# First version of a hand-synchronised MLA attention plus MoE-LoRA gate kernel: start phase, two-head pair loop with a shared filler ring in PSUM, residual tail

A Trainium2 kernel in raw Bass, reviewed for correctness before it was run.

## The reference

~~~python
import numpy as np
import jax
import jax.numpy as jnp
def _softmax(x, axis=-1):
    return jax.nn.softmax(x, axis=axis)
def _gelu(x):
    return jax.nn.gelu(x, approximate=True)
def _silu(x):
    return jax.nn.silu(x)
def _sigmoid(x):
    return jax.nn.sigmoid(x)
def _layernorm(x, axis=-1, eps=1e-05):
    m = jnp.mean(x, axis=axis, keepdims=True)
    v = jnp.var(x, axis=axis, keepdims=True)
    return (x - m) / jnp.sqrt(v + eps)
def _scatter_add(tgt, idx, src, axis=0):
    return tgt.at[idx].add(src)
def _segment_sum(src, seg, n):
    return jax.ops.segment_sum(src, seg, n)
kernel_name = 'mk_recurrent_d1_jaxref_r8_0c49fc'
def setup_inputs(seed: int=0):
    np.random.seed(seed)
    _w = jnp.asarray
    def _L0_attn_setup():
        import jax, jax.numpy as jnp
        import numpy as np
        B, S, H = (1, 256, 512)
        NH = 32
        QK_NOPE, QK_ROPE, V_DIM = (128, 64, 128)
        Q_LORA, KV_LORA = (192, 64)
        EPS = 1e-06
        def _rms_norm(x, w):
            return x * jax.lax.rsqrt(jnp.mean(x * x, axis=-1, keepdims=True) + EPS) * w
        def _rope_cos_sin(seqlen, dim):
            freqs = 1.0 / 10000.0 ** (jnp.arange(0, dim, 2, dtype=jnp.float32) / dim)
            t = jnp.arange(seqlen, dtype=jnp.float32)
            ang = jnp.outer(t, freqs)
            return (jnp.cos(ang), jnp.sin(ang))
        def _apply_rope(x, cos, sin):
            x1 = x[..., 0::2]
            x2 = x[..., 1::2]
            r1 = x1 * cos - x2 * sin
            r2 = x1 * sin + x2 * cos
            return jnp.stack([r1, r2], axis=-1).reshape(x.shape)
        key = jax.random.key(seed)
        ks = jax.random.split(key, 7)
        s = 0.02
        return {'x': jax.random.normal(ks[0], (B, S, H), jnp.float32), 'wq_a': jax.random.normal(ks[1], (Q_LORA, H), jnp.float32) * s, 'q_norm_w': jnp.ones((Q_LORA,), jnp.float32), 'wq_b': jax.random.normal(ks[2], (NH * (QK_NOPE + QK_ROPE), Q_LORA), jnp.float32) * s, 'wkv_a': jax.random.normal(ks[3], (KV_LORA + QK_ROPE, H), jnp.float32) * s, 'kv_norm_w': jnp.ones((KV_LORA,), jnp.float32), 'wkv_b': jax.random.normal(ks[4], (NH * (QK_NOPE + V_DIM), KV_LORA), jnp.float32) * s, 'wo': jax.random.normal(ks[5], (H, NH * V_DIM), jnp.float32) * s}
    _L0_attn_in = _L0_attn_setup()
    def _L0_ffn_setup():
        import jax, jax.numpy as jnp
        import numpy as np
        B, S, D, O, E, R = (2, 512, 512, 512, 8, 16)
        TOP_K = 2
        SCALING = 32.0 / 16.0
        key = jax.random.key(seed)
        k = jax.random.split(key, 6)
        x = jax.random.normal(k[0], (B, S, D), dtype=jnp.float32)
        W_base = jax.random.normal(k[1], (O, D), dtype=jnp.float32) * 0.02
        b_base = jax.random.normal(k[2], (O,), dtype=jnp.float32) * 0.02
        W_router = jax.random.normal(k[3], (E, D), dtype=jnp.float32) * 0.01
        lora_A = jax.random.normal(k[4], (E, R, D), dtype=jnp.float32) * (1.0 / np.sqrt(D))
        lora_B = jax.random.normal(k[5], (E, O, R), dtype=jnp.float32) * 0.02
        return {'x': x, 'W_base': W_base, 'b_base': b_base, 'W_router': W_router, 'lora_A': lora_A, 'lora_B': lora_B}
    _L0_ffn_in = _L0_ffn_setup()
    _d = {'L0_attn_x': _L0_attn_in['x'], 'L0_attn_wq_a': _L0_attn_in['wq_a'], 'L0_attn_q_norm_w': _L0_attn_in['q_norm_w'], 'L0_attn_wq_b': _L0_attn_in['wq_b'], 'L0_attn_wkv_a': _L0_attn_in['wkv_a'], 'L0_attn_kv_norm_w': _L0_attn_in['kv_norm_w'], 'L0_attn_wkv_b': _L0_attn_in['wkv_b'], 'L0_attn_wo': _L0_attn_in['wo'], 'L0_ffn_W_base': _L0_ffn_in['W_base'], 'L0_ffn_b_base': _L0_ffn_in['b_base'], 'L0_ffn_W_router': _L0_ffn_in['W_router'], 'L0_ffn_lora_A': _L0_ffn_in['lora_A'], 'L0_ffn_lora_B': _L0_ffn_in['lora_B']}
    _x0 = _d['L0_attn_x']
    _d['L0_attn_x'] = jax.random.normal(jax.random.fold_in(jax.random.key(seed), 1), (2, 512, 512), dtype=_x0.dtype)
    del _x0
    return _d
def reference(L0_attn_x, L0_attn_wq_a, L0_attn_q_norm_w, L0_attn_wq_b, L0_attn_wkv_a, L0_attn_kv_norm_w, L0_attn_wkv_b, L0_attn_wo, L0_ffn_W_base, L0_ffn_b_base, L0_ffn_W_router, L0_ffn_lora_A, L0_ffn_lora_B):
    def _L0_attn_ref(x, wq_a, q_norm_w, wq_b, wkv_a, kv_norm_w, wkv_b, wo):
        import jax, jax.numpy as jnp
        import numpy as np
        B, S, H = (1, 256, 512)
        NH = 32
        QK_NOPE, QK_ROPE, V_DIM = (128, 64, 128)
        Q_LORA, KV_LORA = (192, 64)
        EPS = 1e-06
        def _rms_norm(x, w):
            return x * jax.lax.rsqrt(jnp.mean(x * x, axis=-1, keepdims=True) + EPS) * w
        def _rope_cos_sin(seqlen, dim):
            freqs = 1.0 / 10000.0 ** (jnp.arange(0, dim, 2, dtype=jnp.float32) / dim)
            t = jnp.arange(seqlen, dtype=jnp.float32)
            ang = jnp.outer(t, freqs)
            return (jnp.cos(ang), jnp.sin(ang))
        def _apply_rope(x, cos, sin):
            x1 = x[..., 0::2]
            x2 = x[..., 1::2]
            r1 = x1 * cos - x2 * sin
            r2 = x1 * sin + x2 * cos
            return jnp.stack([r1, r2], axis=-1).reshape(x.shape)
        b, s, _ = x.shape
        cos, sin = _rope_cos_sin(s, QK_ROPE)
        q = _rms_norm(x @ wq_a.T, q_norm_w) @ wq_b.T
        q = q.reshape(b, s, NH, QK_NOPE + QK_ROPE)
        q_nope, q_pe = (q[..., :QK_NOPE], q[..., QK_NOPE:])
        q_pe = _apply_rope(q_pe, cos[None, :, None, :], sin[None, :, None, :])
        kv = x @ wkv_a.T
        kv_c, k_pe = (kv[..., :KV_LORA], kv[..., KV_LORA:])
        k_pe = _apply_rope(k_pe, cos[None, :, :], sin[None, :, :])
        kv_up = _rms_norm(kv_c, kv_norm_w) @ wkv_b.T
        kv_up = kv_up.reshape(b, s, NH, QK_NOPE + V_DIM)
        k_nope, v = (kv_up[..., :QK_NOPE], kv_up[..., QK_NOPE:])
        scale = 1.0 / jnp.sqrt(jnp.float32(QK_NOPE + QK_ROPE))
        scores = (jnp.einsum('bshd,bthd->bhst', q_nope, k_nope) + jnp.einsum('bshd,btd->bhst', q_pe, k_pe)) * scale
        causal = jnp.tril(jnp.ones((s, s), bool))
        scores = jnp.where(causal[None, None], scores, jnp.finfo(scores.dtype).min)
        probs = jax.nn.softmax(scores, axis=-1)
        out = jnp.einsum('bhst,bthd->bshd', probs, v).reshape(b, s, NH * V_DIM)
        return out @ wo.T
    def _L0_ffn_ref(x, W_base, b_base, W_router, lora_A, lora_B):
        import jax, jax.numpy as jnp
        import numpy as np
        B, S, D, O, E, R = (2, 512, 512, 512, 8, 16)
        TOP_K = 2
        SCALING = 32.0 / 16.0
        d = x.shape[-1]
        n_experts = W_router.shape[0]
        xf = x.reshape(-1, d)
        logits = xf @ W_router.T
        probs = jax.nn.softmax(logits, axis=-1)
        topk_p, topk_i = jax.lax.top_k(probs, TOP_K)
        topk_p = topk_p / jnp.sum(topk_p, axis=-1, keepdims=True)
        w = jnp.sum(jax.nn.one_hot(topk_i, n_experts, dtype=xf.dtype) * topk_p[..., None], axis=1)
        h = jnp.einsum('td,erd->ter', xf, lora_A)
        lora_out = jnp.einsum('ter,eor,te->to', h, lora_B, w) * SCALING
        base = x @ W_base.T + b_base
        return base + lora_out.reshape(x.shape[:-1] + (W_base.shape[0],))
    x = L0_attn_x
    xn = _layernorm(x, axis=-1)
    s = _L0_attn_ref(xn, L0_attn_wq_a, L0_attn_q_norm_w, L0_attn_wq_b, L0_attn_wkv_a, L0_attn_kv_norm_w, L0_attn_wkv_b, L0_attn_wo)
    g = _silu(_L0_ffn_ref(xn, L0_ffn_W_base, L0_ffn_b_base, L0_ffn_W_router, L0_ffn_lora_A, L0_ffn_lora_B))
    x = x + s * g
    return x
_drawn_inputs = setup_inputs
def setup_inputs(seed=0):
    import zlib
    import numpy as np
    out = dict(_drawn_inputs(seed))
    spreads = {'L0_attn_q_norm_w': (1.0, 0.6), 'L0_attn_kv_norm_w': (1.0, 0.6)}
    factors = {'L0_attn_wq_a': 8.0,
     'L0_attn_wq_b': 8.0,
     'L0_attn_wkv_a': 5.975,
     'L0_attn_wkv_b': 4.929,
     'L0_attn_wo': 6.521,
     'L0_ffn_W_base': 8.0,
     'L0_ffn_b_base': 26.484,
     'L0_ffn_W_router': 8.0,
     'L0_ffn_lora_A': 8.0,
     'L0_ffn_lora_B': 8.0}
    for name, (base, spread) in spreads.items():
        noise = np.random.default_rng([zlib.crc32(name.encode()), seed]).standard_normal(out[name].shape)
        drawn = base * np.exp(spread * noise) if base else spread * noise
        out[name] = jnp.asarray(drawn.astype(out[name].dtype))
    for name, factor in factors.items():
        out[name] = (out[name] * factor).astype(out[name].dtype)
    return out
~~~

## The kernel

A first version; none has passed the check yet.

The kernel computes layernorm, latent attention with absorbed key weights, the routed LoRA feed-forward gate and the gated residual in one program on five engines with explicit semaphores. Matrices are split into high and low parts (f32r, and f16 for probabilities and latents) so that three fast matmuls reach near-fp32 accuracy. The attention steps run as a software pipeline. Weight absorption, query projection, output merge, output transposes and output projection are slotted between steps as "fillers" that share two PSUM banks in a ring. The six middle iterations run as a hardware loop whose wait values `W` derives from the loop register.

~~~python
import concourse.bass as bass
from concourse import mybir
from contextlib import ExitStack
f32 = mybir.dt.float32
f32r = mybir.dt.float32r
f16 = mybir.dt.float16
bf16 = mybir.dt.bfloat16
u32 = mybir.dt.uint32
ALU = mybir.AluOpType
ACT = mybir.ActivationFunctionType
AX = mybir.AxisListType
P = 128
B, S, D = 2, 512, 512
NT = B * S // P
KD = D // P
NH, NOPE, ROPE, VD = 32, 128, 64, 128
QL, KL = 192, 64
NE, R = 8, 16
EPS_LN, EPS_RMS = 1e-5, 1e-6
LORA_SCALE = 32.0 / 16.0
NQ = S // P
HP = 2
NP = NH // HP
GP = 2
NI = NP // GP
UPI = GP * B * HP
NU = NI * UPI
SPI = UPI * NQ
NN = NU * NQ
OPI = GP * B
NO = NI * OPI
C1 = QL + KL + ROPE + NE * R + NE
cQ, cC, cK, cH, cL = 0, QL, QL + KL, QL + KL + ROPE, QL + KL + ROPE + NE * R
PS = 1024.0
MASKED = -1e37
SWAP = [i ^ 1 for i in range(32)]
wQ = 0
wR = wQ + HP * 256
wK = wR + 2 * HP * ROPE
WAF = wK + HP * KL
wV = 0
wO = wV + HP * KL
WMF = wO + HP * D
def fillers(it, s):
    pair, uu, qt = it * GP + s // 16, (s % 16) // 4, s % 4
    out = []
    if qt == 0 and UPI * it + s // 4 + 2 < NU:
        out.append(("q", UPI * it + s // 4 + 2))
    if uu == 0 and qt == 1 and pair + 1 < NP:
        out.append(("A", pair + 1))
    if s % 8 == 3 and OPI * it + s // 8 >= 1:
        out.append(("OT", OPI * it + s // 8 - 1))
    if s in OUT_STEPS and it >= 1:
        out.append(("out", NT * (it - 1) + OUT_STEPS.index(s)))
    if s in M_STEPS:
        out.append(("M", GP * it + M_STEPS.index(s)))
    return out
OUT_STEPS = [5, 6, 9, 10, 13, 14, 15, 18]
M_STEPS = [22, 26]
START = [("A", 0), ("q", 0), ("q", 1)]
DRAIN = [("OT", NO - 1)] + [("out", NT * (NI - 1) + t) for t in range(NT)]
RING = {}
for _item in START + [i for it in range(NI) for s in range(SPI) for i in fillers(it, s)] + DRAIN:
    RING[_item] = len(RING)
RPI = sum(len(fillers(1, s)) for s in range(SPI))
def W(it, value, rate):
    return value if isinstance(it, int) else it * rate + (value - rate)
def attention_kernel(nc, x, w1, wb, lbt, wp, qw, kvw, bb, cosq, sinq, cosk, sink, identd, maskd, identbd,
                     iotad, out):
    ctx = ExitStack()
    with ctx:
        def sb(name, shape, dt=f32):
            return ctx.enter_context(nc.sbuf_tensor(name, shape, dt))
        def sem(name):
            return ctx.enter_context(nc.semaphore(name))
        bank = [ctx.enter_context(nc.psum_tensor(f"bank{i}", [P, 512], f32)) for i in range(8)]
        sBank, tBank, oBank, rBank = bank[0:2], bank[2:4], bank[4:6], bank[6:8]
        ident = sb("ident", [P, P])
        identb = sb("identb", [P, P], bf16)
        mask = sb("mask", [P, P], bf16)
        CQ = sb("CQ", [P, S])
        SQ = sb("SQ", [P, S])
        CK = sb("CK", [P, NQ, ROPE])
        SK = sb("SK", [P, NQ, ROPE])
        qwb = sb("qwb", [P, QL])
        kvwb = sb("kvwb", [P, KL])
        kvcol = sb("kvcol", [P, 1])
        kvs = sb("kvs", [P, 1])
        bbb = sb("bbb", [P, D])
        iota = sb("iota", [P, NE])
        lbT = sb("lbT", [P, D])
        kTh, kTl = sb("kTh", [P, B * S], f32r), sb("kTl", [P, B * S], f32r)
        ch, cl = sb("ch", [P, NT, KL], f16), sb("cl", [P, NT, KL], f16)
        R1, R2, R3 = (sb(f"R{i}", [P, B * S], f32r) for i in (1, 2, 3))
        gate = sb("gate", [P, NT, D])
        Wbuf = sb("Wbuf", [P, 2 * (WAF + WMF)])
        WA = [Wbuf[:, i * WAF:(i + 1) * WAF] for i in range(2)]
        WM = [Wbuf[:, 2 * WAF + i * WMF:2 * WAF + (i + 1) * WMF] for i in range(2)]
        w1raw = Wbuf[:, 0:KD * C1].rearrange("p (k c) -> p k c", k=KD)
        wbraw = Wbuf[:, KD * D:2 * KD * D].rearrange("p (k c) -> p k c", k=KD)
        QWh = [sb(f"QWh{i}", [P, 2, HP, P], f32r) for i in range(2)]
        QWl = [sb(f"QWl{i}", [P, 2, HP, P], f32r) for i in range(2)]
        q32 = [sb(f"q32_{i}", [P, S]) for i in range(2)]
        qs = [sb(f"qs{i}", [P, S]) for i in range(2)]
        qh = [sb(f"qh{i}", [P, S], f32r) for i in range(4)]
        ql = [sb(f"ql{i}", [P, S], f32r) for i in range(4)]
        nmax = sb("nmax", [P, 8])
        sums = sb("sums", [P, 4, NQ * HP])
        rinv = sb("rinv", [P, 2, NQ * HP])
        s_x = [sem(f"x{t}") for t in range(NT)]
        s_const, s_w1d, s_wbd = sem("constants_loaded"), sem("w1_loaded"), sem("wb_loaded")
        s_wa = [sem(f"query_weights{i}_loaded") for i in range(2)]
        s_wm = [sem(f"merge_weights{i}_loaded") for i in range(2)]
        s_wh, s_wl = sem("weights_high"), sem("weights_low")
        s_dv, s_sq = sem("vector_chain"), sem("sqrt_done")
        s_rms = sem("rms_done")
        s_varq = sem("variance_ready")
        s_xn, s_xt, s_xh, s_xl = sem("xn_ready"), sem("xT_psum"), sem("xT_high"), sem("xT_low")
        s_pr, s_prc, s_ba, s_zb = sem("proj_psum"), sem("proj_copied"), sem("base_psum"), sem("base_added")
        s_ms = sem("mean_squares_ready")
        s_kq, s_qk, s_qkh, s_qkl = sem("kc_qn_ready"), sem("kcqn_psum"), sem("kcqn_high"), sem("kcqn_low")
        s_pool = sem("gpsimd_chain")
        s_ed, s_ex = sem("router_gap_ready"), sem("router_exp")
        s_hw, s_ht, s_htc = sem("lora_hidden_ready"), sem("lora_hiddenT_psum"), sem("lora_hiddenT_copied")
        s_lo, s_z, s_ez, s_g = sem("lora_psum"), sem("z_ready"), sem("exp_z"), sem("gate_ready")
        s_full, s_drained = sem("filler_psum"), sem("filler_drained")
        s_hi = sem("filler_high")
        s_wrh, s_wr = sem("rope_weights_high"), sem("rope_weights_split")
        s_qv, s_qa, s_qh, s_ql = sem("q_sin"), sem("q_roped"), sem("q_high"), sem("q_low")
        s_S, s_max, s_exp = sem("scores"), sem("row_max"), sem("row_exp")
        s_T, s_ph, s_pl = sem("probsT"), sem("probsT_high"), sem("probsT_low")
        s_PV, s_ri, s_o = sem("latent_out"), sem("row_sums_inverted"), sem("latent_out_normed")
        s_acc, s_acc0 = sem("acc_added"), sem("acc_zeroed")
        s_fin, s_fm, s_fx, s_xr, s_out = (sem("attn_out_final"), sem("gated"), sem("residual_added"),
                                          sem("x_reloaded"), sem("stored"))
        def dup(t):
            return t
        def unit_of(n):
            return n // NQ
        start_ctx = ExitStack()
        def st(name, shape, dt=f32):
            return start_ctx.enter_context(nc.sbuf_tensor(name, shape, dt))
        xin = [st(f"xin{i}", [P, D]) for i in range(4)]
        xn = [st(f"xn{i}", [P, D]) for i in range(2)]
        xTh = [st(f"xTh{i}", [P, KD, P], f32r) for i in range(3)]
        xTl = [st(f"xTl{i}", [P, KD, P], f32r) for i in range(3)]
        w1h, w1l = st("w1h", [P, KD, C1], f32r), st("w1l", [P, KD, C1], f32r)
        wbh, wbl = st("wbh", [P, KD, D], f32r), st("wbl", [P, KD, D], f32r)
        pr = st("pr", [P, NT, C1])
        qn = st("qn", [P, NT, 256])
        kc = st("kc", [P, NT, KL + ROPE])
        stats = st("stats", [P, NT, 6])
        mv = st("mv", [P, NT, 2])
        rstd = st("rstd", [P, NT])
        junk = st("junk", [P, QL])
        ms = st("ms", [P, NT, 2])
        cf = st("cf", [P, NT, KL])
        t2 = st("t2", [P, NT, ROPE])
        top = st("top", [P, NT, 8])
        topi = st("topi", [P, NT, 8], u32)
        idx = st("idx", [P, NT, 2])
        gap = st("gap", [P, NT])
        eg = st("eg", [P, NT])
        p12 = st("p12", [P, 2, NT])
        oh = st("oh", [P, 2, NT, NE])
        hw = st("hw", [P, NT, NE * R])
        hwT = st("hwT", [P, NT, P])
        ez = [st(f"ez{i}", [P, D]) for i in range(2)]
        start_ctx.close()
        Pr = [sb(f"probs{i}", [P, S]) for i in range(4)]
        Ph = [sb(f"probsTh{i}", [P, S], f16) for i in range(4)]
        Pl = [sb(f"probsTl{i}", [P, S], f16) for i in range(4)]
        osb = [sb(f"osb{i}", [P, NQ, P]) for i in range(2)]
        OTh, OTl = sb("OTh", [P, GP, B * S], f32r), sb("OTl", [P, GP, B * S], f32r)
        Mh, Ml = sb("Mh", [P, GP, D], f32r), sb("Ml", [P, GP, D], f32r)
        acc = sb("acc", [P, NT, D])
        block = ctx.enter_context(nc.Block())
        x_t = x.rearrange("b (q p) d -> p (b q) d", p=P)
        out_t = out.rearrange("b (q p) d -> p (b q) d", p=P)
        xres = [Wbuf[:, t * D:(t + 1) * D] for t in range(NT)]
        @block.sync
        def _(sp):
            for t in range(NT):
                if t >= 4:
                    sp.wait_ge(s_xn, t - 3)
                sp.dma_start(xin[t % 4][:, :], x_t[:, t, :]).then_inc(s_x[t], 16)
                if t == 1:
                    sp.dma_start(w1raw, w1).then_inc(s_w1d, 16)
                if t == 3:
                    sp.dma_start(wbraw, wb).then_inc(s_wbd, 16)
            def load(it, p, pair, which):
                if which == 0:
                    sp.dma_start(WA[p % 2], wp[pair, :, 0:WAF]).then_inc(s_wa[p % 2], 16)
                else:
                    sp.dma_start(WM[p % 2], wp[pair, :, WAF:WAF + WMF]).then_inc(s_wm[p % 2], 16)
            sp.wait_ge(s_wl, 1)
            load(0, 0, 0, 0)
            load(0, 1, 1, 0)
            sp.wait_ge(s_wl, 2)
            load(0, 0, 0, 1)
            load(0, 1, 1, 1)
            sp.wait_ge(s_drained, RING["A", 0] + 1)
            sp.wait_ge(s_wr, 1)
            load(0, 2, 2, 0)
            def loads(it, k):
                for j in range(GP):
                    p = GP * k + j + 1
                    if p + 2 < NP:
                        nxt = p + 2 if isinstance(it, int) else sp.snap(it * GP + (j + 3))
                        sp.wait_ge(s_drained, W(it, RING["A", p] + 1, RPI))
                        sp.wait_ge(s_wr, W(it, p + 1, GP))
                        load(it, p, nxt, 0)
                for j in range(GP):
                    p = GP * k + j
                    if p + 2 < NP:
                        nxt = p + 2 if isinstance(it, int) else sp.snap(it * GP + (j + 2))
                        sp.wait_ge(s_drained, W(it, RING["M", p] + 1, RPI))
                        load(it, p, nxt, 1)
            loads(0, 0)
            with sp.Fori(1, NI - 2) as i:
                loads(i, 1)
            loads(NI - 2, NI - 2)
            loads(NI - 1, NI - 1)
            sp.wait_ge(s_drained, RING["M", NP - 1] + 1)
            sp.dma_start(Wbuf[:, :].rearrange("p (t d) -> p t d", t=NT), x_t).then_inc(s_xr, 16)
            for t in range(NT):
                sp.wait_ge(s_fx, t + 1)
                sp.dma_start(out_t[:, t, :], acc[:, t, :]).then_inc(s_out, 16)
            sp.wait_ge(s_out, 16 * NT)
        @block.tensor
        def _(pe):
            pe.wait_ge(s_const, 16 * 15)
            three = ((0, 0), (0, 1), (1, 0))
            def x_transposes(t):
                pe.wait_ge(s_xn, t + 1)
                if t >= 2:
                    pe.wait_ge(s_xl, t - 1)
                for k in range(KD):
                    mm = pe.transpose(bank[t % 2][:, k * P:(k + 1) * P], xn[t % 2][:, k * P:(k + 1) * P], ident[:, :])
                mm.then_inc(s_xt, 1)
            def project(t):
                pe.wait_ge(s_xl, t + 1)
                if t == 0:
                    pe.wait_ge(s_wl, 1)
                if t >= 2:
                    pe.wait_ge(s_prc, t - 1)
                n = 0
                for k in range(KD):
                    for a, b in three:
                        mm = pe.matmul(bank[2 + t % 2][:, 0:C1], (xTh, xTl)[a][t % 3][:, k, :],
                                       (w1h, w1l)[b][:, k, :], start=(n == 0), stop=(n == 3 * KD - 1))
                        n += 1
                mm.then_inc(s_pr, 1)
            def base(t):
                if t == 0:
                    pe.wait_ge(s_wl, 2)
                if t >= 2:
                    pe.wait_ge(s_zb, t - 1)
                n = 0
                for k in range(KD):
                    for a, b in three:
                        mm = pe.matmul(bank[4 + t % 2][:, :], (xTh, xTl)[a][t % 3][:, k, :],
                                       (wbh, wbl)[b][:, k, :], start=(n == 0), stop=(n == 3 * KD - 1))
                        n += 1
                mm.then_inc(s_ba, 1)
            x_transposes(0)
            for t in range(NT):
                if t + 1 < NT:
                    x_transposes(t + 1)
                project(t)
                if t >= 1:
                    base(t - 1)
            base(NT - 1)
            def key_query_transposes(t):
                if t % NQ == 0:
                    pe.wait_ge(s_kq, t // NQ + 1)
                if t >= 2:
                    pe.wait_ge(s_qkl, t - 1)
                for j, src in enumerate((kc[:, t, :], qn[:, t, 0:P], qn[:, t, P:2 * P])):
                    mm = pe.transpose(bank[6 + t % 2][:, j * P:(j + 1) * P], src, ident[:, :])
                mm.then_inc(s_qk, 1)
            for t in range(NT):
                key_query_transposes(t)
            def ring_slot(it, item):
                r = RING[item]
                if r == 0:
                    pe.wait_ge(s_qkl, NT)
                if r >= 2:
                    pe.wait_ge(s_drained, W(it, r - 1, RPI))
                return rBank[r % 2]
            def absorb(it, p):
                dst = ring_slot(it, ("A", p))
                pe.wait_ge(s_wa[p % 2], W(it, 16 * (p // 2 + 1), 16 * GP // 2))
                w = WA[p % 2]
                for c in range(2):
                    for h in range(HP):
                        o = (c * HP + h) * KL
                        mm = pe.matmul(dst[:, o:o + KL], w[:, wQ + h * 256 + c * P:wQ + h * 256 + (c + 1) * P],
                                       w[:, wK + h * KL:wK + (h + 1) * KL], start=True, stop=True)
                mm.then_inc(s_full, 1)
            def query(it, u):
                p, b, h = u // 4, (u // 2) % 2, u % 2
                dst = ring_slot(it, ("q", u))
                if u % 4 == 0:
                    pe.wait_ge(s_drained, W(it, RING["A", p] + 1, RPI))
                    pe.wait_ge(s_wr, W(it, p + 1, GP))
                h_, l_ = QWh[p % 2], QWl[p % 2]
                cols = slice(b * S, (b + 1) * S)
                work = ((h_, 0, R1), (h_, 0, R2), (l_, 0, R1), (h_, 1, R3), (l_, 1, R3))
                for n, (w, c, r) in enumerate(work):
                    mm = pe.matmul(dst[:, :], w[:, c, h, :], r[:, cols], start=(n == 0), stop=(n == 4))
                mm.then_inc(s_full, 1)
            def merge(it, p):
                dst = ring_slot(it, ("M", p))
                pe.wait_ge(s_wm[p % 2], W(it, 16 * (p // 2 + 1), 16 * GP // 2))
                w = WM[p % 2]
                for h in range(HP):
                    mm = pe.matmul(dst[h * KL:(h + 1) * KL, :], w[:, wV + h * KL:wV + (h + 1) * KL],
                                   w[:, wO + h * D:wO + (h + 1) * D], start=True, stop=True)
                mm.then_inc(s_full, 1)
            def out_transposes(it, ob):
                dst = ring_slot(it, ("OT", ob))
                pe.wait_ge(s_o, W(it, ob + 1, OPI))
                for q in range(NQ):
                    mm = pe.transpose(dst[:, q * P:(q + 1) * P], osb[ob % 2][:, q, :], ident[:, :])
                mm.then_inc(s_full, 1)
            def out_project(it, ot):
                g, t = ot // NT, ot % NT
                dst = ring_slot(it, ("out", ot))
                if t == 0:
                    pe.wait_ge(s_drained, W(it, RING["OT", OPI * (g + 1) - 1] + 1, RPI))
                n = 0
                for j in range(GP):
                    for a, b in three:
                        mm = pe.matmul(dst[:, :], (OTh, OTl)[a][:, j, t * P:(t + 1) * P], (Mh, Ml)[b][:, j, :],
                                       start=(n == 0), stop=(n == 3 * GP - 1))
                        n += 1
                mm.then_inc(s_full, 1)
            fill = {"A": absorb, "q": query, "M": merge, "OT": out_transposes, "out": out_project}
            def scores(it, n):
                u, qt = unit_of(n), n % NQ
                b = (u // 2) % 2
                if qt == 0:
                    pe.wait_ge(s_ql, W(it, u + 1, UPI))
                w = (qt + 1) * P
                dst = sBank[n % 2]
                for m, (a, k) in enumerate(((qh, kTh), (qh, kTl), (ql, kTh))):
                    pe.matmul(dst[:, 0:w], a[u % 4][:, qt * P:(qt + 1) * P], k[:, b * S:b * S + w],
                              start=(m == 0), stop=False)
                pe.matmul(dst[:, w - P:w], identb[:, :], mask[:, :], start=False, stop=True).then_inc(s_S, 1)
            def transposes(it, n):
                pe.wait_ge(s_exp, W(it, n + 1, SPI))
                if n >= 2:
                    pe.wait_ge(s_pl, W(it, n - 1, SPI))
                for k in range(n % NQ + 1):
                    mm = pe.transpose(tBank[n % 2][:, k * P:(k + 1) * P], Pr[n % 4][:, k * P:(k + 1) * P], ident[:, :])
                mm.then_inc(s_T, 1)
            def times_latents(it, n):
                u, qt = unit_of(n), n % NQ
                b, h, ob = (u // 2) % 2, u % 2, u // 2
                pe.wait_ge(s_pl, W(it, n + 1, SPI))
                if h == 0 and qt == 0 and ob >= 2:
                    pe.wait_ge(s_o, W(it, ob - 1, OPI))
                dst = oBank[ob % 2][:, (qt * HP + h) * KL:(qt * HP + h + 1) * KL]
                m, last = 0, 3 * (qt + 1) - 1
                for k in range(qt + 1):
                    for a, c in ((Ph, ch), (Ph, cl), (Pl, ch)):
                        mm = pe.matmul(dst, a[n % 4][:, k * P:(k + 1) * P], c[:, b * NQ + k, :],
                                       start=(m == 0), stop=(m == last))
                        m += 1
                mm.then_inc(s_PV, 1)
            for kind, i in START:
                fill[kind](0, i)
            for g in range(2):
                pe.wait_ge(s_hw, 1)
                for j in range(4):
                    mm = pe.transpose(bank[g][:, j * P:(j + 1) * P], hw[:, 4 * g + j, :], ident[:, :])
                mm.then_inc(s_ht, 1)
            for t in range(NT):
                pe.wait_ge(s_htc, t // 4 + 1)
                if t == 0:
                    pe.wait_ge(s_prc, NT)
                    pe.wait_ge(s_zb, NT)
                if t >= 4:
                    pe.wait_ge(s_z, t - 3)
                pe.matmul(bank[2 + t % 4][:, :], hwT[:, t, :], lbT[:, :], start=True, stop=True).then_inc(s_lo, 1)
            pe.wait_ge(s_z, NT)
            pe.wait_ge(s_htc, 2)
            def step(it, k, s):
                n = SPI * k + s
                transposes(it, n)
                if n + 2 < NN:
                    scores(it, n + 2)
                for kind, i in fillers(k, s):
                    fill[kind](it, i)
                if n >= 2:
                    times_latents(it, n - 2)
            scores(0, 0)
            scores(0, 1)
            for s in range(SPI):
                step(0, 0, s)
            with pe.Fori(1, NI - 1) as i:
                for s in range(SPI):
                    step(i, 1, s)
            for s in range(SPI):
                step(NI - 1, NI - 1, s)
            times_latents(0, NN - 2)
            times_latents(0, NN - 1)
            for kind, i in DRAIN:
                fill[kind](0, i)
        @block.scalar
        def _(act):
            pairs = ((ident, identd), (identb, identbd), (mask, maskd), (CQ, cosq), (SQ, sinq), (CK, cosk),
                     (SK, sink), (iota, iotad), (lbT, lbt))
            for dst, src in pairs:
                act.dma_start(dst[:], src).then_inc(s_const, 16)
            act.dma_start(qwb[:, :], qw.partition_broadcast(P)).then_inc(s_const, 16)
            act.dma_start(kvwb[:, :], kvw.partition_broadcast(P)).then_inc(s_const, 16)
            act.dma_start(bbb[:, :], bb.partition_broadcast(P)).then_inc(s_const, 16)
            for h in range(HP):
                act.dma_start(kvcol[h * KL:(h + 1) * KL, :], kvw.rearrange("(c a) -> c a", a=1)).then_inc(s_const, 16)
            act.dma_start(junk[:, 0:NE], iotad).then_inc(s_const, 16)
            def high_x(t):
                act.wait_ge(s_xt, t + 1)
                act.activation(xTh[t % 3][:, :, :], bank[t % 2][:, :].rearrange("p (k t) -> p k t", k=KD),
                               ACT.Copy).then_inc(s_xh, 1)
            def copy_projection(t):
                act.wait_ge(s_pr, t + 1)
                act.activation(pr[:, t, :], bank[2 + t % 2][:, 0:C1], ACT.Copy).then_inc(s_prc, 1)
            def root(t):
                act.wait_ge(s_varq, t + 1)
                act.activation(rstd[:, t:t + 1], mv[:, t, 1:2], ACT.Sqrt).then_inc(s_sq, 1)
            root(0)
            act.wait_ge(s_w1d, 16)
            act.activation(w1h[:, :, :], w1raw, ACT.Copy).then_inc(s_wh, 1)
            root(1)
            high_x(0)
            act.wait_ge(s_wbd, 16)
            act.activation(wbh[:, :, :], wbraw, ACT.Copy).then_inc(s_wh, 1)
            for t in range(NT):
                if t + 2 < NT:
                    root(t + 2)
                if t + 1 < NT:
                    high_x(t + 1)
                copy_projection(t)
                if t % NQ == NQ - 1:
                    b = t // NQ
                    act.wait_ge(s_ms, b + 1)
                    act.activation(ms[:, b * NQ:(b + 1) * NQ, :], ms[:, b * NQ:(b + 1) * NQ, :], ACT.Sqrt)\
                       .then_inc(s_rms, 1)
            for t in range(NT):
                act.wait_ge(s_qk, t + 1)
                src = bank[6 + t % 2]
                for j, dst in enumerate((kTh, R1, R3)):
                    c = act.activation(dst[:, t * P:(t + 1) * P], src[:, j * P:(j + 1) * P], ACT.Copy)
                c.then_inc(s_qkh, 1)
            def high(it, item):
                kind, i = item
                r = RING[item]
                src = rBank[r % 2]
                if kind == "A":
                    act.wait_ge(s_full, W(it, r + 1, RPI))
                    act.activation(QWh[i % 2][:, :, :, 0:KL], src[:, 0:4 * KL].rearrange("p (c h k) -> p c h k", c=2, h=2),
                                   ACT.Copy).then_inc(s_hi, 1)
                    act.activation(QWh[i % 2][:, :, :, KL:P],
                                   WA[i % 2][:, wR:wR + 4 * ROPE].rearrange("p (c h k) -> p c h k", c=2, h=2),
                                   ACT.Copy).then_inc(s_wrh, 1)
                if kind == "M":
                    act.wait_ge(s_full, W(it, r + 1, RPI))
                    act.activation(Mh[:, i % GP, :], src[:, :], ACT.Identity, scale=kvs[:, 0:1]).then_inc(s_hi, 1)
                if kind == "OT":
                    act.wait_ge(s_full, W(it, r + 1, RPI))
                    act.activation(OTh[:, (i // B) % GP, (i % B) * S:(i % B + 1) * S], src[:, :], ACT.Copy).then_inc(s_hi, 1)
            def high_query(it, u):
                act.wait_ge(s_qa, W(it, u + 1, UPI))
                if u >= 4:
                    act.wait_ge(s_S, W(it, NQ * (u - 3), SPI))
                act.activation(qh[u % 4][:, :], q32[u % 2][:, :], ACT.Copy).then_inc(s_qh, 1)
            def exps(it, n):
                u, qt = unit_of(n), n % NQ
                w = (qt + 1) * P
                act.wait_ge(s_max, W(it, n + 1, SPI))
                act.activation(Pr[n % 4][:, 0:w], sBank[n % 2][:, 0:w], ACT.Exp, bias=nmax[:, n % 8:n % 8 + 1],
                               scale=1.0, accum_out=sums[:, (u // 2) % 4, qt * HP + u % 2:qt * HP + u % 2 + 1])\
                   .then_inc(s_exp, 1)
            def high_probs(it, n):
                w = (n % NQ + 1) * P
                act.wait_ge(s_T, W(it, n + 1, SPI))
                if n >= 4:
                    act.wait_ge(s_PV, W(it, n - 3, SPI))
                act.activation(Ph[n % 4][:, 0:w], tBank[n % 2][:, 0:w], ACT.Copy, scale=PS).then_inc(s_ph, 1)
            high(0, ("A", 0))
            high_query(0, 0)
            high_query(0, 1)
            act.wait_ge(s_ed, 1)
            act.activation(eg[:, :], gap[:, :], ACT.Exp).then_inc(s_ex, 1)
            for g in range(2):
                act.wait_ge(s_ht, g + 1)
                act.activation(hwT[:, 4 * g:4 * g + 4, :], bank[g][:, :].rearrange("p (t c) -> p t c", t=4), ACT.Copy)\
                   .then_inc(s_htc, 1)
            for t in range(NT):
                act.wait_ge(s_z, t + 1)
                if t >= 2:
                    act.wait_ge(s_g, t - 1)
                act.activation(ez[t % 2][:, :], gate[:, t, :], ACT.Exp, scale=-1.0).then_inc(s_ez, 1)
            def step(it, k, s):
                n = SPI * k + s
                high_probs(it, n)
                if n + 2 < NN:
                    exps(it, n + 2)
                for item in fillers(k, s):
                    if item[0] == "q":
                        high_query(it, item[1])
                    else:
                        high(it, item)
            act.wait_ge(s_g, NT)
            exps(0, 0)
            exps(0, 1)
            for s in range(SPI):
                step(0, 0, s)
            with act.Fori(1, NI - 1) as i:
                for s in range(SPI):
                    step(i, 1, s)
            for s in range(SPI):
                step(NI - 1, NI - 1, s)
            high(0, DRAIN[0])
        @block.gpsimd
        def _(pool):
            chain = [0]
            def link(ins):
                chain[0] += 1
                ins.then_inc(s_pool, 1)
                pool.wait_ge(s_pool, chain[0])
            pool.wait_ge(s_wh, 1)
            pool.tensor_tensor(w1l[:, :, :], w1raw,
                               w1h[:, :, :].bitcast(f32), ALU.subtract).then_inc(s_wl, 1)
            pool.wait_ge(s_wh, 2)
            pool.tensor_tensor(wbl[:, :, :], wbraw,
                               wbh[:, :, :].bitcast(f32), ALU.subtract).then_inc(s_wl, 1)
            def rope_weights(it, p):
                pool.wait_ge(s_wrh, W(it, p + 1, GP))
                raw = WA[p % 2][:, wR:wR + 4 * ROPE].rearrange("p (c h k) -> p c h k", c=2, h=2)
                hi, lo = QWh[p % 2][:, :, :, KL:P], QWl[p % 2][:, :, :, KL:P]
                pool.tensor_tensor(lo, raw, hi.bitcast(f32), ALU.subtract).then_inc(s_wr, 1)
            def rope(it, u):
                i = u % 2
                if u >= 1:
                    pool.wait_ge(s_ql, W(it, u, UPI))
                if u % 4 == 3 and u // 4 + 1 < NP or u == 0:
                    pool.wait_ge(s_wr, W(it, (u + 1) // 4 + 1, GP))
                if u == 2:
                    pool.wait_ge(s_acc0, 1)
                pool.wait_ge(s_drained, W(it, RING["q", u] + 1, RPI))
                pool.tensor_tensor(qs[i][KL:P, :], qs[i][KL:P, :], SQ[KL:P, :], ALU.mult).then_inc(s_qv, 1)
                pool.wait_ge(s_qv, W(it, u + 1, UPI))
                pool.tensor_tensor(q32[i][KL:P, :], q32[i][KL:P, :], qs[i][KL:P, :], ALU.add).then_inc(s_qa, 1)
                pool.wait_ge(s_qh, W(it, u + 1, UPI))
                pool.tensor_tensor(ql[u % 4][:, :], q32[i][:, :], qh[u % 4][:, :].bitcast(f32), ALU.subtract)\
                    .then_inc(s_ql, 1)
            rope_weights(0, 0)
            rope(0, 0)
            rope(0, 1)
            pool.wait_ge(s_g, NT)
            pool.memset(acc[:, :, :], 0.0).then_inc(s_acc0, 1)
            def step(it, k, s):
                for kind, i in fillers(k, s):
                    if kind == "A":
                        rope_weights(it, i)
                    if kind == "q":
                        rope(it, i)
            for s in range(SPI):
                step(0, 0, s)
            with pool.Fori(1, NI - 1) as i:
                for s in range(SPI):
                    step(i, 1, s)
            for s in range(SPI):
                step(NI - 1, NI - 1, s)
            for t in range(NT):
                if t == 0:
                    pool.wait_ge(s_xr, 16)
                pool.wait_ge(s_fm, t + 1)
                pool.tensor_tensor(acc[:, t, :], acc[:, t, :], xres[t], ALU.add).then_inc(s_fx, 1)
        @block.vector
        def _(dve):
            chain = [0]
            def link(ins):
                chain[0] += 1
                ins.then_inc(s_dv, 1)
                dve.wait_ge(s_dv, chain[0])
            def variance(t):
                dve.wait_ge(s_x[t], 16)
                link(dve.bn_stats(stats[:, t, :], xin[t % 4][:, :]))
                link(dve.bn_aggr(mv[:, t, :], stats[:, t, :]))
                dve.tensor_scalar(mv[:, t, 1:2], mv[:, t, 1:2], EPS_LN, None, ALU.add).then_inc(s_varq, 1)
            def normalise(t):
                dve.wait_ge(s_sq, t + 1)
                link(dve.reciprocal(rstd[:, t:t + 1], rstd[:, t:t + 1]))
                if t >= 2:
                    dve.wait_ge(s_xt, t - 1)
                dve.tensor_scalar(xn[t % 2][:, :], xin[t % 4][:, :], mv[:, t, 0:1], rstd[:, t:t + 1],
                                  ALU.subtract, ALU.mult).then_inc(s_xn, 1)
            def low_x(t):
                dve.wait_ge(s_xh, t + 1)
                dve.tensor_tensor(xTl[t % 3][:, :, :], bank[t % 2][:, :].rearrange("p (k t) -> p k t", k=KD),
                                  xTh[t % 3][:, :, :].bitcast(f32), ALU.subtract).then_inc(s_xl, 1)
            def take_base(t):
                dve.wait_ge(s_ba, t + 1)
                dve.tensor_tensor(gate[:, t, :], bank[4 + t % 2][:, :], bbb[:, :], ALU.add).then_inc(s_zb, 1)
            def squares(t):
                dve.wait_ge(s_prc, t + 1)
                dve.tensor_tensor_reduce(junk[:, :], pr[:, t, cQ:cQ + QL], pr[:, t, cQ:cQ + QL], 1.0 / QL, EPS_RMS,
                                         ALU.mult, ALU.add, ms[:, t, 0:1])
                link(dve.tensor_tensor_reduce(cf[:, t, :], pr[:, t, cC:cC + KL], pr[:, t, cC:cC + KL], 1.0 / KL, EPS_RMS,
                                              ALU.mult, ALU.add, ms[:, t, 1:2]))
            def latents(b):
                ts = slice(b * NQ, (b + 1) * NQ)
                dve.wait_ge(s_rms, b + 1)
                link(dve.reciprocal(ms[:, ts, :], ms[:, ts, :]))
                for t in range(b * NQ, (b + 1) * NQ):
                    dve.scalar_tensor_tensor(out=qn[:, t, 0:QL], in0=pr[:, t, cQ:cQ + QL], scalar=ms[:, t, 0:1],
                                             in1=qwb[:, :], op0=ALU.mult, op1=ALU.mult)
                    dve.tensor_scalar(cf[:, t, :], pr[:, t, cC:cC + KL], ms[:, t, 1:2], None, ALU.mult)
                xk = pr[:, ts, cK:cK + ROPE]
                link(dve.tensor_tensor(kc[:, ts, KL:], xk, CK[:, :, :], ALU.mult))
                dve.tensor_copy(qn[:, ts, QL:256], qn[:, ts, P:QL])
                dve.tensor_copy(ch[:, ts, :], cf[:, ts, :])
                xe = xk.rearrange("p t (j a) -> p t j a", a=2)
                se = SK[:, :, :].rearrange("p t (j a) -> p t j a", a=2)
                te = t2[:, ts, :].rearrange("p t (j a) -> p t j a", a=2)
                dve.tensor_tensor(te[:, :, :, 0], xe[:, :, :, 1], se[:, :, :, 0], ALU.mult)
                link(dve.tensor_tensor(te[:, :, :, 1], xe[:, :, :, 0], se[:, :, :, 1], ALU.mult))
                dve.tensor_tensor(kc[:, ts, KL:], kc[:, ts, KL:], t2[:, ts, :], ALU.add)
                dve.tensor_tensor(cl[:, ts, :], cf[:, ts, :], ch[:, ts, :], ALU.subtract)
                kw = kvwb[:, :].unsqueeze(1).to_broadcast([P, NQ, KL])
                link(dve.tensor_tensor(kc[:, ts, 0:KL], cf[:, ts, :], kw, ALU.mult))
                dve.tensor_scalar(kc[:, ts, 0:KL], kc[:, ts, 0:KL], float(NOPE + ROPE) ** -0.5, None, ALU.mult)\
                   .then_inc(s_kq, 1)
            dve.wait_ge(s_const, 16 * 15)
            dve.tensor_scalar(kvs[:, :], kvcol[:, :], 1.0 / PS, None, ALU.mult)
            variance(0)
            variance(1)
            normalise(0)
            variance(2)
            normalise(1)
            low_x(0)
            for t in range(NT):
                if t + 3 < NT:
                    variance(t + 3)
                if t + 2 < NT:
                    normalise(t + 2)
                if t + 1 < NT:
                    low_x(t + 1)
                if t >= 1:
                    take_base(t - 1)
                squares(t)
                if t % NQ == NQ - 1:
                    dve.tensor_copy(junk[:, 0:1], ms[:, t, 0:1]).then_inc(s_ms, 1)
            take_base(NT - 1)
            latents(0)
            latents(1)
            for t in range(NT):
                dve.wait_ge(s_qkh, t + 1)
                src = bank[6 + t % 2]
                c = slice(t * P, (t + 1) * P)
                dve.tensor_tensor(kTl[:, c], src[:, 0:P], kTh[:, c].bitcast(f32), ALU.subtract)
                dve.tensor_tensor(R2[:, c], src[:, P:2 * P], R1[:, c].bitcast(f32), ALU.subtract)
                dve.tensor_tensor(R3[KL:P, c], src[KL:P, 2 * P:3 * P], R3[KL:P, c].bitcast(f32), ALU.subtract)\
                   .then_inc(s_qkl, 1)
            def drain(it, item):
                kind, i = item
                r = RING[item]
                src = rBank[r % 2]
                if kind == "A":
                    dve.wait_ge(s_hi, W(it, HI[item] + 1, HPI))
                    dst = QWh[i % 2][:, :, :, 0:KL]
                    dve.tensor_tensor(QWl[i % 2][:, :, :, 0:KL], src[:, 0:4 * KL].rearrange("p (c h k) -> p c h k", c=2, h=2),
                                      dst.bitcast(f32), ALU.subtract).then_inc(s_drained, 1)
                if kind == "M":
                    dve.wait_ge(s_hi, W(it, HI[item] + 1, HPI))
                    dve.scalar_tensor_tensor(out=Ml[:, i % GP, :], in0=src[:, :], scalar=kvs[:, 0:1],
                                             in1=Mh[:, i % GP, :].bitcast(f32), op0=ALU.mult, op1=ALU.subtract)\
                       .then_inc(s_drained, 1)
                if kind == "OT":
                    dve.wait_ge(s_hi, W(it, HI[item] + 1, HPI))
                    j, c = (i // B) % GP, slice((i % B) * S, (i % B + 1) * S)
                    dve.tensor_tensor(OTl[:, j, c], src[:, :], OTh[:, j, c].bitcast(f32), ALU.subtract)\
                       .then_inc(s_drained, 1)
                if kind == "q":
                    dve.wait_ge(s_full, W(it, r + 1, RPI))
                    if i >= 2:
                        dve.wait_ge(s_ql, W(it, i - 1, UPI))
                    dve.tensor_tensor(q32[i % 2][:, :], src[:, :], CQ[:, :], ALU.mult)
                    dve.stream_shuffle(qs[i % 2][KL:P, :], src[KL:P, :], SWAP).then_inc(s_drained, 1)
                if kind == "out":
                    t = i % NT
                    dve.wait_ge(s_full, W(it, r + 1, RPI))
                    if i == 0 or not isinstance(it, int):
                        dve.wait_ge(s_acc0, 1)
                    ins = dve.tensor_tensor(acc[:, t, :], acc[:, t, :], src[:, :], ALU.add)
                    ins.then_inc(s_drained, 1)
                    if i >= NT * (NI - 1):
                        dve.wait_ge(s_drained, r + 1)
                        dve.tensor_tensor(acc[:, t, :], acc[:, t, :], gate[:, t, :], ALU.mult).then_inc(s_fm, 1)
            for item in START:
                drain(0, item)
            for t in range(NT):
                ins = dve.max(top[:, t, :], pr[:, t, cL:cL + NE])
            link(ins)
            for t in range(NT):
                ins = dve.max_index(topi[:, t, :], top[:, t, :], pr[:, t, cL:cL + NE])
            link(ins)
            dve.tensor_tensor(gap[:, :], top[:, :, 1], top[:, :, 0], ALU.subtract).then_inc(s_ed, 1)
            link(dve.tensor_copy(idx[:, :, :], topi[:, :, 0:2]))
            dve.wait_ge(s_ex, 1)
            link(dve.tensor_scalar(p12[:, 1, :], eg[:, :], 1.0, None, ALU.add))
            link(dve.reciprocal(p12[:, 0, :], p12[:, 1, :]))
            link(dve.tensor_tensor(p12[:, 1, :], eg[:, :], p12[:, 0, :], ALU.mult))
            for j in range(2):
                for t in range(NT):
                    ins = dve.tensor_scalar(oh[:, j, t, :], iota[:, :], idx[:, t, j:j + 1], p12[:, j, t:t + 1],
                                            ALU.is_equal, ALU.mult)
            link(ins)
            link(dve.tensor_tensor(oh[:, 0, :, :], oh[:, 0, :, :], oh[:, 1, :, :], ALU.add))
            for t in range(NT):
                ins = dve.scalar_tensor_tensor(out=hw[:, t, :].rearrange("p (e r) -> p e r", e=NE),
                                               in0=pr[:, t, cH:cH + NE * R].rearrange("p (e r) -> p e r", e=NE),
                                               scalar=LORA_SCALE,
                                               in1=oh[:, 0, t, :].unsqueeze(2).to_broadcast([P, NE, R]),
                                               op0=ALU.mult, op1=ALU.mult)
            ins.then_inc(s_hw, 1)
            for t in range(NT):
                dve.wait_ge(s_lo, t + 1)
                dve.tensor_tensor(gate[:, t, :], gate[:, t, :], bank[2 + t % 4][:, :], ALU.add).then_inc(s_z, 1)
            for t in range(NT):
                dve.wait_ge(s_ez, t + 1)
                e = ez[t % 2]
                link(dve.tensor_scalar(e[:, :], e[:, :], 1.0, None, ALU.add))
                link(dve.reciprocal(e[:, :], e[:, :]))
                dve.tensor_tensor(gate[:, t, :], gate[:, t, :], e[:, :], ALU.mult).then_inc(s_g, 1)
            def row_max(it, n):
                w = (n % NQ + 1) * P
                dve.wait_ge(s_S, W(it, n + 1, SPI))
                dve.tensor_reduce(nmax[:, n % 8:n % 8 + 1], sBank[n % 2][:, 0:w], AX.X, ALU.max, negate=True)\
                   .then_inc(s_max, 1)
            def low_probs(it, n):
                w = (n % NQ + 1) * P
                dve.wait_ge(s_ph, W(it, n + 1, SPI))
                dve.scalar_tensor_tensor(out=Pl[n % 4][:, 0:w], in0=tBank[n % 2][:, 0:w], scalar=PS,
                                         in1=Ph[n % 4][:, 0:w], op0=ALU.mult, op1=ALU.subtract).then_inc(s_pl, 1)
            def normalise_block(it, ob):
                dve.wait_ge(s_PV, W(it, NQ * HP * (ob + 1), SPI))
                dve.reciprocal(rinv[:, ob % 2, :], sums[:, ob % 4, :]).then_inc(s_ri, 1)
                dve.wait_ge(s_ri, W(it, ob + 1, OPI))
                dve.tensor_tensor(osb[ob % 2][:, :, :].rearrange("p q (h c) -> p (q h) c", h=HP),
                                  oBank[ob % 2][:, :].rearrange("p (m c) -> p m c", c=KL),
                                  rinv[:, ob % 2, :].unsqueeze(2).to_broadcast([P, NQ * HP, KL]), ALU.mult)\
                   .then_inc(s_o, 1)
            def step(it, k, s):
                n = SPI * k + s
                if n + 2 < NN:
                    row_max(it, n + 2)
                low_probs(it, n)
                if s % 8 == 2 and n > 8:
                    normalise_block(it, OPI * k + s // 8 - 1)
                for item in fillers(k, s):
                    drain(it, item)
            row_max(0, 0)
            row_max(0, 1)
            for s in range(SPI):
                step(0, 0, s)
            with dve.Fori(1, NI - 1) as i:
                for s in range(SPI):
                    step(i, 1, s)
            for s in range(SPI):
                step(NI - 1, NI - 1, s)
            normalise_block(0, NO - 1)
            for item in DRAIN:
                drain(0, item)
HI = {}
for _item in RING:
    if _item[0] in ("A", "M", "OT"):
        HI[_item] = len(HI)
HPI = 2 * GP + OPI
_OUTS = [((B, S, D), "float32")]
def _tables():
    import numpy as np
    freqs = (1.0 / 10000.0 ** (np.arange(0, ROPE, 2, dtype=np.float32) / np.float32(ROPE))).astype(np.float32)
    ang = np.outer(np.arange(S, dtype=np.float32), freqs).astype(np.float32)
    cos, sin = np.cos(ang).astype(np.float32), np.sin(ang).astype(np.float32)
    c2 = np.repeat(cos, 2, axis=1)
    s2 = np.stack([-sin, sin], axis=-1).reshape(S, ROPE)
    scale = np.float32(float(NOPE + ROPE) ** -0.5)
    cosq = np.concatenate([np.ones((KL, S), np.float32), c2.T], axis=0)
    sinq = np.concatenate([np.zeros((KL, S), np.float32), s2.T], axis=0)
    cosk = (c2 * scale).reshape(NQ, P, ROPE).transpose(1, 0, 2)
    sink = (s2 * scale).reshape(NQ, P, ROPE).transpose(1, 0, 2)
    mask = np.triu(np.full((P, P), MASKED, np.float32), 1)
    return cosq, sinq, cosk, sink, np.eye(P, dtype=np.float32), mask, np.tile(np.arange(NE, dtype=np.float32), (P, 1))
def kernel(**inputs):
    import numpy as np
    import ml_dtypes
    import concourse.bacc as _bacc
    from concourse.bass_utils import run_bass_kernel_spmd as _run
    a = {k.replace("L0_attn_", "").replace("L0_ffn_", ""): np.asarray(v) for k, v in inputs.items()}
    def by_rows(w):
        return w.reshape(KD, P, -1).transpose(1, 0, 2)
    w1 = by_rows(np.concatenate([a["wq_a"].T, a["wkv_a"].T, a["lora_A"].reshape(NE * R, D).T, a["W_router"].T], axis=1))
    wb = by_rows(a["W_base"].T)
    lbt = a["lora_B"].transpose(0, 2, 1).reshape(NE * R, D)
    wqb = a["wq_b"].reshape(NP, HP, NOPE + ROPE, QL)
    nope = wqb[:, :, :NOPE, :].transpose(0, 2, 1, 3)
    nope = np.concatenate([nope, nope[..., P:QL]], axis=-1).reshape(NP, P, HP * 256)
    rope = wqb[:, :, NOPE:, :].transpose(0, 3, 1, 2)
    rope = np.stack([rope[:, 0:P], np.concatenate([rope[:, P:QL], rope[:, P:QL]], axis=1)], axis=2)
    rope = rope.reshape(NP, P, 2 * HP * ROPE)
    wkv = a["wkv_b"].reshape(NP, HP, 2, P, KL).transpose(0, 3, 2, 1, 4).reshape(NP, P, 2 * HP * KL)
    wo = a["wo"].T.reshape(NP, HP, VD, D).transpose(0, 2, 1, 3).reshape(NP, P, HP * D)
    wp = np.concatenate([nope, rope, wkv, wo], axis=-1)
    cosq, sinq, cosk, sink, ident, mask, iota = _tables()
    arrays_in = [a["x"], w1, wb, lbt, wp, a["q_norm_w"], a["kv_norm_w"], a["b_base"], cosq, sinq, cosk, sink,
                 ident, mask.astype(ml_dtypes.bfloat16), ident.astype(ml_dtypes.bfloat16), iota]
    names = ["x", "w1", "wb", "lbt", "wp", "qw", "kvw", "bb", "cosq", "sinq", "cosk", "sink", "ident", "mask",
             "identb", "iota"]
    nc = _bacc.Bacc("TRN2", target_bir_lowering=False, num_devices=1)
    arrays, args = {}, []
    for name, v in zip(names, arrays_in):
        v = np.ascontiguousarray(v)
        arrays[f"in_{name}"] = v
        args.append(nc.dram_tensor(f"in_{name}", v.shape, mybir.dt.from_np(v.dtype), kind="ExternalInput").ap())
    args.append(nc.dram_tensor("out_0", _OUTS[0][0], f32, kind="ExternalOutput").ap())
    attention_kernel(nc, *args)
    r = _run(nc, [arrays], core_ids=[0])
    return r.results[0]["out_0"]
~~~

## The check

The check is the build for the chip, then a run in the instruction-level simulator with its race detector on. The run must end, and the outputs must be finite and agree with the reference within bounds. The ways it can end:

A. it passes
B. a data race: two accesses to the same memory (SBUF, PSUM or DRAM) that nothing orders, a PSUM bank conflict among them
C. a semaphore race: a wait that different increments can meet, or an increment or clear that is not ordered with a wait and can change what the wait sees
D. deadlock or hang: instructions wait on each other for ever, whether the build finds the cycle, the simulator stops, or the run times out
E. NaN or inf turns up in an output or on the way
F. wrong values: finite, but they differ from the reference by more than the check allows
G. a read of memory that was never written or still holds another tile's data, or an access out of bounds
H. the build refuses the kernel: no space, an operand or instruction that the hardware rules do not allow, or a check of the builder such as low-precision accumulation
I. the chip stops the program with an error

## The review, before the run

**Space.** Persistent SBUF is about 100.6 KB per partition and the start tensors add about 101.2 KB. The peak is near 201.8 KB, against roughly 208 KiB usable on trn2 (Trainium skill, SBUF page). The later tensors need 61.4 KB. PSUM is exactly eight banks.

**Reuse of start memory.** `Pr`, `Ph`, `Pl`, `osb`, `OTh`/`OTl`, `Mh`/`Ml` and `acc` lie over `xin`, `xn`, `xTh`/`xTl`, the split weights and part of `pr`. `act.wait_ge(s_g, NT)` and the same wait on gpsimd precede the first such writes. By then the vector engine has consumed `s_ba`, `s_lo` and `s_ez`, so every start reader is done.

**`Wbuf`.**
- `WA` loads wait `s_wl` 1 and `WM` loads wait `s_wl` 2. `WM[0]` starts at 1792, inside `w1raw`'s 1824 columns, so its later wait is sufficient.
- Reloads wait `s_drained` for the item, and `s_wr` for the rope columns.
- The x reload waits for M(15). Query 60 waited for `s_wr` 16 earlier on the tensor engine, so gpsimd's last read is covered.

**Ring counts.**
- START holds 3 items, iteration 0 holds 15, iterations 1–6 hold 24 each, iteration 7 holds 21 and DRAIN 9, for 192 in total.
- `RPI`=24 is even, so bank parity survives the loop. `HPI`=8 matches 2 A + 2 M + 4 OT, and iteration 1 starts at HI index 8.
- Each item raises `s_full` and `s_drained` once.
- `ring_slot` waits for item r−2. No step has two fillers, so that item is always drained in an earlier step.

**`OTh` and `Mh` reuse.**
- Outputs t0–t3 run at s=5,6,9,10, and OT(4it) overwrites batch 0 at s=11.
- t4–t7 end at s=18, and OT(4it+1) follows at s=19. M follows at s=22 and 26.
- ScalarE writes only after `s_full` of the later item, so tensor-engine order protects the reads.

**Scores and probabilities.**
- `scores(n+2)` follows the `s_exp` n+1 wait in `transposes(n)`.
- `tBank` is guarded by `s_pl` n−1, and `Ph` by `s_PV` n−3.
- `qh` is guarded by `s_S` 4(u−3), and `ql` follows through `s_qh`.
- `oBank` waits `s_o` ob−1.
- ScalarE and VectorE read one bank in turn: `s_max` orders scores, `s_ph` orders transposes, `s_hi` orders the ring. The collision rule in the skill's PSUM page is respected.

**Same-engine hazards.** Vector read-after-write pairs have `link`, `s_ri`, or `s_drained` r+1 before the gate multiply. Older dependencies close through other engines. GpSimd waits `s_qv`, then `s_qh`, before reading its own results.

**Deadlock.** In the start pipeline, `normalise(1)` needs `root(1)`, which waits on `s_varq` from `variance(1)`, earlier on the vector engine, and stands behind the wait for the `w1` DMA. OT(ob) at step 8ob+11 needs `normalise_block` at 8ob+10, which needs `times_latents(8ob+7)` from tensor step 8ob+9. All waits point backwards.

**Loop and DMA counts.** Sync covers 0, 1–5, 6 and 7, and the other engines cover 0, 1–6 and 7. `s_const` receives 9+3+2+1 = 15 DMAs and is waited at 240. Each weight slot has one DMA in flight per semaphore.

**Maths.**
- Chunk 1 duplicates latent rows 128–191 and `R3` holds [high; low], so five matmuls give the product but for the low-by-low part of chunk 0.
- The rope swap signs, the 192^-0.5 folded into the keys, 1/`PS` folded into `kvs`, and the two-way softmax from `gap` all match the reference.
- 1024·p fits f16. The −1e37 mask stays finite and its exponential is 0.

**PSUM flags.** Several groups share a bank, but each finishes before the next starts. Clearing bits does not clear data (skill, PSUM page).

**Least trusted place.** In `scores`, three f32r matmuls cover `0:w`, but the only `stop=True` is a bf16 mask matmul over `w - P:w`. The written bits give the right sum. A strict builder or simulator check on groups could object. The positional arguments of `tensor_tensor_reduce` and the register-valued waits also rest on the API.

Chances: A 0.61, B 0.10, C 0.05, D 0.04, E 0.02, F 0.06, G 0.03, H 0.08, I 0.01.

Forecast: A

## The result

The version passed the check.

## Why

The check passed. The run shown is a single pass with no part left out, so the explanation below comes from the code and from counts.

**Overlaid start memory.** `start_ctx.close()` lets 61,440 bytes of later tensors lie over the first part of the 101,152-byte start area. `Pr` falls on `xin`, and `acc` falls on `wbh`'s tail, `wbl` and part of `pr`. ScalarE runs `act.wait_ge(s_g, NT)` before `exps(0, 0)`, and GpSimd runs `pool.wait_ge(s_g, NT)` before the `memset` of `acc`. VectorE raises `s_g` to `NT` only after it has itself waited for all `s_ba`, `s_lo` and `s_ez`. Without the GpSimd wait, zeros could land in `pr` before `hw` is built from it.

**`Wbuf`.** It holds the raw start weights, then the pair weights, then the reloaded x.
- `WA` spans floats 0 to 1792, inside `w1raw` (0 to 1824), so `s_wl` 1 is enough.
- `WM` spans 1792 to 4096. It covers 32 columns of `w1raw` and all of `wbraw`, so it needs `sp.wait_ge(s_wl, 2)`. With `s_wl` 1 the DMA would race with the reads of `wbraw`.

**The filler ring.** The bank `rBank[r % 2]` is fixed when the loop body is built.
- START has 3 items and iteration 0 has 15, so the loop body starts at r=18.
- Each loop trip adds `RPI`=24, so the parity repeats. With 23, a trip would end and the next begin on the same bank, while `ring_slot` asks only that item r−2 be drained.
- `HPI`=8 matches: HI index 0 belongs to START, 1 to 7 to iteration 0, and iteration 1 starts at 8.
- `n % 8`, `u % 4`, `(u // 2) % 4` and `ob % 2` also repeat, because a trip advances them by 32, 8, 4 and 4.

**`OTh` reuse.** Outputs t0 to t3 run at steps 5, 6, 9 and 10, and `OT` rewrites batch 0 from step 11. Outputs t4 to t7 end at step 18, and batch 1 is rewritten from step 19. Moving the entry 10 in `OUT_STEPS` to 12 would put that projection after the rewriting transposes, so it would read the block just rewritten: item r−2 of its slot would be that `OT` item.

**Loop edge.** The sync engine loops over `sp.Fori(1, NI - 2)` and unrolls the last two trips. One more looped trip would compute `it * GP + (j + 3)` = 16 for j=1, past the sixteen pairs of `wp`. The test `p + 2 < NP` is decided when the program is built. In the looped trips it sees the `p` of `k` = 1, not the trip's own pair, so it cannot stop the load there.

**Attention banks.** `s_max` puts ScalarE's read of `sBank` after VectorE's, and `s_exp` n+1 precedes `scores(n+2)`. `s_ph` and then `s_pl` do the same for `tBank`, and `s_o` for `oBank`. Each accumulation group ends before the next opens in its bank, so clearing the written-bits does no harm.

**Semaphores.** Each compute semaphore that is raised has one producing engine. `s_const` is waited at its full total of 240, and each weight slot has one DMA in flight on its own semaphore.

**Numerics.** `PS`·p is at most 1024, which f16 holds, and the factor returns as 1/`PS` in `kvs`. The mask value −1e37 is finite. `R3` holds high rows above low rows against duplicated weights, so five matmuls give the query but for the low-by-low product of chunk 0.

The pass does not settle how close the output came to the error bound, nor which waits are redundant. It does show that the build and the simulator accept a group whose only `stop=True` covers part of its columns.

## On a chip

The pass leaves open speed and the accuracy of the activation tables: the skill's ScalarE page gives measured errors of up to 165 ULP for exp and 58 ULP for sqrt on [1,2), and nothing shown says whether the simulator reproduces them. The ordering should carry over, because the code guards shared PSUM banks with increments on the producing instructions and waits between dependent vector and GpSimd instructions, as the skill asks; no chip run is shown.

## The review in hindsight

The forecast was right. The deciding step was the numeric count of the ring: 3, 15, 24 per trip, 21 and 9. Together with the even `RPI` and with `HPI`=8, it covers the ring's banks and the `s_full`, `s_drained` and `s_hi` wait values in the hardware loop. The step-by-step check of `OUT_STEPS` against the `OT` and `M` steps closed another dangerous reuse.

The place it trusted least, the `stop=True` on a part of the columns in `scores`, was accepted. The caution was fair, since no page states how a builder checks a group's end.

One explanation was incomplete. The review justified the later `WM` wait by saying that `WM[0]` starts "inside `w1raw`'s 1824 columns". That overlap is only 32 columns, and a finished `w1raw` needs only `s_wl` 1. The reason for `s_wl` 2 is that `WM` covers all of `wbraw`. The conclusion was still correct.

It also listed the sync engine's different loop split without saying why it differs: a looped trip at `it` = 6, the sixth, would fetch pair 16.

## What to carry to other kernels

When a loop body is built once and run for several trips, check that every modulus used for a bank or buffer divides what a trip adds to its index, and that every wait's rate equals the increments per trip. Where buffers share memory, list the exact ranges and find the last reader of each overlapped range, not only of the nearest one. Check that edge tests decided at build time are not needed inside the looped trips. Where a PSUM bank holds several groups, check that each ends before the next opens, since a new group's start clears the bank's written-bits though not its data, and that no other engine accesses the bank while TensorE writes to it (skill, PSUM page).
